# Order of the quaternion-rotation accumulation for the first expert, read directly from PSUM

A Trainium2 kernel in raw Bass, reviewed for correctness before it was run.

## The reference

~~~python
import numpy as np
import jax
import jax.numpy as jnp
def _softmax(x, axis=-1):
    return jax.nn.softmax(x, axis=axis)
def _gelu(x):
    return jax.nn.gelu(x, approximate=True)
def _silu(x):
    return jax.nn.silu(x)
def _sigmoid(x):
    return jax.nn.sigmoid(x)
def _layernorm(x, axis=-1, eps=1e-05):
    m = jnp.mean(x, axis=axis, keepdims=True)
    v = jnp.var(x, axis=axis, keepdims=True)
    return (x - m) / jnp.sqrt(v + eps)
def _scatter_add(tgt, idx, src, axis=0):
    return tgt.at[idx].add(src)
def _segment_sum(src, seg, n):
    return jax.ops.segment_sum(src, seg, n)
kernel_name = 'mk_adaln_ffn_d1_seqx_r2_fff9f0'
def setup_inputs(seed: int=0):
    np.random.seed(seed)
    _w = jnp.asarray
    def _rec_inputs():
        import jax
        import jax.numpy as jnp
        _rk = jax.random.key(seed)
        x = -0.0003929 + 0.9999 * jax.random.normal(jax.random.fold_in(_rk, 1), (4, 1024, 512), jnp.float32)
        _lenS = 1024 - jax.random.randint(jax.random.fold_in(_rk, 7), (4,), 0, max(1, 1024 // 4) + 1, jnp.int32)
        _lenS2 = 1024 - jax.random.randint(jax.random.fold_in(_rk, 8), (4,), 0, max(1, 1024 // 4) + 1, jnp.int32)
        cond_256 = -0.0209273 + 1.04763 * jax.random.normal(jax.random.fold_in(_rk, 11), (4, 128), jnp.float32)
        return (x, cond_256)
    x, cond_256 = _rec_inputs()
    def _L0_cond_setup():
        import jax, jax.numpy as jnp
        import numpy as np
        EPS = 1e-08
        def hamilton(q1, q2):
            w1, x1, y1, z1 = (q1[..., i, :] for i in range(4))
            w2, x2, y2, z2 = (q2[..., i, :] for i in range(4))
            w = w1 * w2 - x1 * x2 - y1 * y2 - z1 * z2
            x = w1 * x2 + x1 * w2 + y1 * z2 - z1 * y2
            y = w1 * y2 - x1 * z2 + y1 * w2 + z1 * x2
            z = w1 * z2 + x1 * y2 - y1 * x2 + z1 * w2
            return jnp.stack([w, x, y, z], axis=-2)
        def _normalize(q):
            return q / jnp.sqrt(jnp.sum(q * q, axis=0, keepdims=True) + EPS)
        key = jax.random.key(seed)
        k1, k2, k3, k4 = jax.random.split(key, 4)
        B, T, d_model = (4, 2048, 512)
        quat_dim = d_model // 4
        x = jax.random.normal(k1, (B, T, d_model), dtype=jnp.float32)
        q_left = jax.random.normal(k2, (4, quat_dim), dtype=jnp.float32)
        q_right = jax.random.normal(k3, (4, quat_dim), dtype=jnp.float32)
        spectral_gate = jax.random.uniform(k4, (1, 1, 1, quat_dim), dtype=jnp.float32)
        return {'x': x, 'q_left': q_left, 'q_right': q_right, 'spectral_gate': spectral_gate}
    _L0_cond_all = _L0_cond_setup()
    _L0_cond_in = {k: v for k, v in _L0_cond_all.items() if k in ('q_right', 'spectral_gate')}
    del _L0_cond_all
    def _L0_ffn_setup():
        import jax, jax.numpy as jnp
        import numpy as np
        E = 8
        K = 2
        D = 512
        H = 2048
        CAP_FACTOR = 1.0
        key = jax.random.key(seed)
        ks = jax.random.split(key, 5)
        x = jax.random.normal(ks[0], (4, 1024, D), jnp.float32)
        gate_w = jax.random.normal(ks[1], (E, D), jnp.float32) * 0.02
        fc1_w = jax.random.normal(ks[2], (E, H, D), jnp.float32) * 0.02
        fc1_b = jnp.zeros((E, 1, H), jnp.float32)
        fc2_w = jax.random.normal(ks[3], (E, H, D), jnp.float32) * 0.02
        fc2_b = jnp.zeros((E, 1, D), jnp.float32)
        return {'x': x, 'gate_w': gate_w, 'fc1_w': fc1_w, 'fc1_b': fc1_b, 'fc2_w': fc2_w, 'fc2_b': fc2_b}
    _L0_ffn_all = _L0_ffn_setup()
    _L0_ffn_in = {k: v for k, v in _L0_ffn_all.items() if k in ('gate_w', 'fc1_w', 'fc1_b', 'fc2_w', 'fc2_b')}
    del _L0_ffn_all
    return {'x': x, 'cond_256': cond_256, 'L0_cond_q_right': _L0_cond_in['q_right'], 'L0_cond_spectral_gate': _L0_cond_in['spectral_gate'], 'L0_ffn_gate_w': _L0_ffn_in['gate_w'], 'L0_ffn_fc1_w': _L0_ffn_in['fc1_w'], 'L0_ffn_fc1_b': _L0_ffn_in['fc1_b'], 'L0_ffn_fc2_w': _L0_ffn_in['fc2_w'], 'L0_ffn_fc2_b': _L0_ffn_in['fc2_b']}
def reference(x, cond_256, L0_cond_q_right, L0_cond_spectral_gate, L0_ffn_gate_w, L0_ffn_fc1_w, L0_ffn_fc1_b, L0_ffn_fc2_w, L0_ffn_fc2_b):
    import jax
    import jax.numpy as jnp
    def _L0_cond_ref(x, q_left, q_right, spectral_gate):
        import jax, jax.numpy as jnp
        import numpy as np
        EPS = 1e-08
        def hamilton(q1, q2):
            w1, x1, y1, z1 = (q1[..., i, :] for i in range(4))
            w2, x2, y2, z2 = (q2[..., i, :] for i in range(4))
            w = w1 * w2 - x1 * x2 - y1 * y2 - z1 * z2
            x = w1 * x2 + x1 * w2 + y1 * z2 - z1 * y2
            y = w1 * y2 - x1 * z2 + y1 * w2 + z1 * x2
            z = w1 * z2 + x1 * y2 - y1 * x2 + z1 * w2
            return jnp.stack([w, x, y, z], axis=-2)
        def _normalize(q):
            return q / jnp.sqrt(jnp.sum(q * q, axis=0, keepdims=True) + EPS)
        B, T, d_model = x.shape
        quat_dim = d_model // 4
        x_quat = x.reshape(B, T, 4, quat_dim)
        x_spectral = jnp.fft.fft(x_quat, axis=1)
        x_filtered = jnp.fft.ifft(x_spectral * spectral_gate, axis=1).real.astype(x.dtype)
        q_left_n = _normalize(q_left)
        q_right_n = _normalize(q_right)
        conj_sign = jnp.array([1.0, -1.0, -1.0, -1.0], dtype=x.dtype)[:, None]
        q_right_conj = q_right_n * conj_sign
        x_right = hamilton(x_filtered, q_right_conj)
        x_rotated = hamilton(q_left_n, x_right)
        return x_rotated.reshape(B, T, d_model)
    def _L0_ffn_ref(x, gate_w, fc1_w, fc1_b, fc2_w, fc2_b):
        import jax, jax.numpy as jnp
        import numpy as np
        E = 8
        K = 2
        D = 512
        H = 2048
        CAP_FACTOR = 1.0
        B, S, Dm = x.shape
        xf = x.reshape(-1, Dm)
        N = xf.shape[0]
        cap = int(K * CAP_FACTOR * ((N + E - 1) // E))
        logits = xf @ gate_w.T
        scores = jax.nn.softmax(logits, axis=-1)
        topv, topi = jax.lax.top_k(scores, K)
        gates = topv / jnp.sum(topv, axis=-1, keepdims=True)
        offset = jnp.zeros((E,), jnp.int32)
        locs = []
        for j in range(K):
            mask = jax.nn.one_hot(topi[:, j], E, dtype=jnp.int32)
            loc_in = jnp.cumsum(mask, axis=0) - 1 + offset[None, :]
            locs.append(jnp.take_along_axis(loc_in, topi[:, j:j + 1], axis=1)[:, 0])
            offset = offset + mask.sum(axis=0)
        loc = jnp.stack(locs, axis=1)
        valid = loc < cap
        flat_idx = jnp.where(valid, topi * cap + loc, 0)
        w = valid.astype(xf.dtype)
        disp = jnp.zeros((E * cap, Dm), xf.dtype)
        disp = disp.at[flat_idx.reshape(-1)].add((xf[:, None, :] * w[:, :, None]).reshape(-1, Dm))
        de = disp.reshape(E, cap, Dm)
        h = jax.nn.relu(jnp.einsum('ecd,ehd->ech', de, fc1_w) + fc1_b)
        eo = jnp.einsum('ech,ehd->ecd', h, fc2_w) + fc2_b
        gathered = eo.reshape(E * cap, Dm)[flat_idx]
        out = jnp.sum(gathered * (gates * w)[:, :, None], axis=1)
        return out.reshape(B, S, Dm)
    x = x + _L0_ffn_ref(_L0_cond_ref(x, cond_256, L0_cond_q_right, L0_cond_spectral_gate), L0_ffn_gate_w, L0_ffn_fc1_w, L0_ffn_fc1_b, L0_ffn_fc2_w, L0_ffn_fc2_b)
    return x
_drawn_inputs = setup_inputs
def setup_inputs(seed=0):
    import zlib
    import numpy as np
    out = dict(_drawn_inputs(seed))
    spreads = {'L0_ffn_fc1_b': (0.0, 0.1), 'L0_ffn_fc2_b': (0.0, 0.1)}
    factors = {}
    for name, (base, spread) in spreads.items():
        noise = np.random.default_rng([zlib.crc32(name.encode()), seed]).standard_normal(out[name].shape)
        drawn = base * np.exp(spread * noise) if base else spread * noise
        out[name] = jnp.asarray(drawn.astype(out[name].dtype))
    for name, factor in factors.items():
        out[name] = (out[name] * factor).astype(out[name].dtype)
    return out
~~~

## The kernel before

This version failed with a data race:

~~~text
PsumBankConflict: PSUM bank conflict (core 0): DVE READ(ps) and the earlier Activation READ(ps) both use PSUM bank 0, partitions 0-31, and nothing orders them: the earlier instruction is Activation instruction #52 and engine DVE is only synchronized with Activation instructions through #49. Two engines may not access one 2048-byte PSUM bank within the same 32-partition quadrant at the same time, reads included and whether or not their bytes overlap (here partitions 0-127 on Activation and 0-127 on DVE): the bank is one single-ported RAM per partition and the hardware does not arbitrate. On trn2 the NEFF runs to completion and NRT reports TRAINIUM_NC_ERROR_TYPE_PSUM_COLLISION (NRT_EXEC_COMPLETED_WITH_ERR, code 1004), a colliding read can return corrupted data and a colliding Activation or DVE write is mostly dropped; measured for every pairing of a PE write, an Activation read or write and a DVE read or write in one block, clean across quadrants and across banks. Order the two with a semaphore wait, or put them on different banks. (neuron-cc's scheduler fences such pairs, in a pass concourse does not run; Tile serializes the accesses to each PSUM bank.)
Prior Instruction I-2633 : ACT Activation out=[dt.float32@yfull_set+3072:[[4096, 128], [1, 256]]] in=[dt.float32@ps_set:[[4096, 128], [1, 256]], 0, dt.float32@rot_set+12:[[16, 128], [1, 1]], 0] func=ActivationFunctionType.Copy  update:S[y0_done]++1
[cut]
~~~

Parts that the change does not touch are left out, as marked.

~~~python
from contextlib import ExitStack
import concourse.bass as bass
from concourse import mybir
F32 = mybir.dt.float32
F32R = mybir.dt.float32r
I32 = mybir.dt.int32
BF16 = mybir.dt.bfloat16
ACT = mybir.ActivationFunctionType
ALU = mybir.AluOpType
X = mybir.AxisListType.X
ds = bass.ds
P = 128
def program(nc, x, cond, q_right, spectral, gate_w, fc1_w, fc1_b, fc2_w, fc2_b, out):
    B, S, D = x.shape
    E, H, _ = fc1_w.shape
    TOKENS = B * S
    TOPK = 2
    CAP = TOPK * (TOKENS // E)
    Q = D // P
    TJ = TOKENS // P
    HT = H // P
    SLAB = 512
    SB = SLAB // P
    BLOCKS = E * CAP // P
    GROUPS = HT // 2
    STEPS = 2 * HT
    UNIT = SLAB // 2
    XC = 4
    CHUNKS = TJ // XC
    XBUF = 4
    LAG = 3
    UNITS = CHUNKS * Q
    JH = TJ // 2
    BLK = 32
    W1_DMAS = P // BLK
    SKIP = 2 * TOKENS
# ... lines 37 to 39 left out
    EO = (4, 0)
# ... lines 41 to 47 left out
    slots_dram = nc.dram_tensor("slots_dram", [2, 2, P, D], F32, kind="Internal").ap()
    gates_dram = nc.dram_tensor("gates_dram", [TOKENS * E, 1], F32, kind="Internal").ap()
    ctx = ExitStack()
    with ctx:
        def sb(name, shape, dt=F32, where=ctx):
            return where.enter_context(nc.sbuf_tensor(name, shape, dt))
        def sem(name):
            return ctx.enter_context(nc.semaphore(name))
# ... lines 56 to 149 left out
        ps = ctx.enter_context(nc.psum_tensor("ps", [P, 8, SLAB], F32))
# ... lines 151 to 184 left out
        cut_out, cut_in, cut_T = sem("cut_out"), sem("cut_in"), sem("cut_T")
        x_T, y0_done, rotated = sem("x_T"), sem("y0_done"), sem("rotated")
        yt_done, yc_hi_ready, yc_ready = sem("yt_done"), sem("yc_hi_ready"), sem("yc_ready")
        p1_done, p2_done, p3_done, p4_done = sem("p1_done"), sem("p2_done"), sem("p3_done"), sem("p4_done")
# ... lines 189 to 207 left out
        def _(sp):
# ... lines 209 to 247 left out
            for e in range(E):
                last = e == E - 1
                for g in range(GROUPS):
                    G, N = e * GROUPS + g, e * STEPS + 2 * g
# ... lines 252 to 263 left out
                for k in range(-2, HT - 2):
                    N = e * STEPS + HT + 2 + k
# ... lines 266 to 272 left out
        def _(pool):
# ... lines 274 to 282 left out
            NEGATIVE = (((0, 1), (0, 2), (0, 3), (1, 2), (2, 3), (3, 1)), ((1, 0), (1, 2), (2, 0), (2, 3), (3, 0), (3, 1)))
# ... lines 284 to 352 left out
        def _(act):
# ... lines 354 to 387 left out
            def y_high(e, slot, made, src):
                act.wait_ge(rotated, 12 * (e + 1))
                if made:
                    act.wait_ge(yt_done, 4 * e + made)
# ... lines 392 to 418 left out
            for u in range(4):
                act.wait_ge(x_T, 2 * (u + 1))
                y0(u, xth[:, 4 * u, :], lambda i: yfull[:, i, u * UNIT:(u + 1) * UNIT])
                if u == 1:
                    take_b1(0)
            act.wait_ge(rotated, 6)
            act.activation(yc_hi[:, B11, :, :], yfull[:, 0:2, 0:SLAB], ACT.Copy).then_inc(yc_hi_ready, 1)
            act.activation(yc_hi[:, B21, :, :], yfull[:, 2:4, 0:SLAB], ACT.Copy).then_inc(yc_hi_ready, 1)
# ... lines 427 to 431 left out
            for e in range(E):
                last = e == E - 1
                keep_p1(e * GROUPS, e * STEPS)
                for g in range(GROUPS):
                    G, N = e * GROUPS + g, e * STEPS + 2 * g
# ... lines 437 to 459 left out
                                   ).then_inc(h_hi_ready, 1)
                    act.wait_ge(c22_done, G + 1)
                    act.activation(s3[:, :], bank, ACT.Relu, bias=b1_now[:, 2 * g + 1:2 * g + 2]).then_inc(c21_kept, 1)
                    if G + 2 < E * GROUPS:
                        w1_high(G + 2)
                for k in range(-2, HT - 2):
                    N = e * STEPS + HT + 2 + k
                    if not last:
                        if k == 0:
                            take_b1(e + 1)
                        if k == 1:
                            y_high(e + 1, B11, 0, yfull[:, 0:2, 0:SLAB])
                        if k == 2:
                            y_high(e + 1, B21, 0, yfull[:, 2:4, 0:SLAB])
                        if k == 5:
                            y_high(e + 1, T2, 3, yfull[:, 0:2, 0:SLAB])
                        if k == 6:
                            y_high(e + 1, T1, 2, yfull[:, 0:2, SLAB:2 * SLAB])
                        if k == 7:
                            y_high(e + 1, T3, 1, t3)
                        if k == 9:
                            y_high(e + 1, B22, 0, yfull[:, 2:4, SLAB:2 * SLAB])
                        if k == 10:
                            y_high(e + 1, T4, 4, yfull[:, 0:2, SLAB:2 * SLAB])
                    if k == -2:
                        act.wait_ge(c12_done, GROUPS * (e + 1))
                    await_step(act, N - 4)
                    act.activation(h_hi[:, N % 4, :], h1[:, N % HT, :], ACT.Relu).then_inc(h_hi_ready, 1)
                    w2_high(N)
        @block.vector
        def _(dve):
            chain = [0]
            def link(ins):
                chain[0] += 1
                ins.then_inc(dve_chain, 1)
                dve.wait_ge(dve_chain, chain[0])
            dve.wait_ge(small_T, 1)
            dve.tensor_copy(gwT[:, :, :].rearrange("p q e -> p (q e)"), gw_ps)
            link(dve.tensor_copy(qq[:, :], small_ps))
            link(dve.tensor_tensor(sq[:, :, :].rearrange("p a q -> p (a q)"), qq[:, 0:2 * Q], qq[:, 0:2 * Q], ALU.mult))
            link(dve.tensor_reduce(nrm[:, 0:2], sq[:, :, :], X, ALU.add))
            dve.tensor_scalar(nrm[:, 0:2], nrm[:, 0:2], 1e-8, None, ALU.add).then_inc(squares_ready, 1)
            dve.wait_ge(norms_ready, 1)
            link(dve.reciprocal(nrm[:, 0:2], nrm[:, 2:4]))
            for a in range(2):
                lastop = dve.tensor_scalar(qn[:, a, :], qq[:, a * Q:(a + 1) * Q], nrm[:, a:a + 1], None, ALU.mult)
            link(lastop)
            MOVES = ((0, slice(0, 4), slice(0, 4)), (1, slice(0, 4, 2), slice(1, 4, 2)), (1, slice(1, 4, 2), slice(0, 4, 2)),
                     (2, slice(0, 2), slice(2, 4)), (2, slice(2, 4), slice(0, 2)), (3, slice(0, 1), slice(3, 4)),
                     (3, slice(1, 2), slice(2, 3)), (3, slice(2, 3), slice(1, 2)), (3, slice(3, 4), slice(0, 1)))
            for i, to, k in MOVES:
                lastop = dve.tensor_copy(spread[:, :, i, to], qn[:, :, k])
            link(lastop)
            dve.wait_ge(signs_ready, 1)
            dve.tensor_tensor(factor[:, 0, :, :], spread[:, 0, :, :], sign[:, 0, :, :], ALU.mult)
            link(dve.scalar_tensor_tensor(factor[:, 1, :, :], spread[:, 1, :, :], qq[:, 2 * Q:2 * Q + 1], sign[:, 1, :, :],
                                          ALU.mult, ALU.mult))
            link(dve.tensor_tensor(rot_terms[:, :, :, :], factor[:, 0, :, :].unsqueeze(2).to_broadcast([P, Q, Q, Q]),
                                   factor[:, 1, :, :].rearrange("p m j -> p j m").unsqueeze(1).to_broadcast([P, Q, Q, Q]),
                                   ALU.mult))
            link(dve.reduce_sum(rot[:, :, :], rot_terms[:, :, :, :], X))
            link(dve.tensor_tensor(grot_terms[:, :, :, :],
                                   rot[:, :, :].rearrange("p i j -> p j i").unsqueeze(2).to_broadcast([P, Q, E, Q]),
                                   gwT[:, :, :].rearrange("p i e -> p e i").unsqueeze(1).to_broadcast([P, Q, E, Q]),
                                   ALU.mult))
            link(dve.reduce_sum(grot[:, :, :], grot_terms[:, :, :, :], X))
            link(dve.tensor_copy(grot_hl[:, :, 0:E], grot[:, :, :]))
            dve.tensor_tensor(grot_hl[:, :, E:2 * E], grot[:, :, :], grot_hl[:, :, 0:E].bitcast(F32), ALU.subtract
                              ).then_inc(grot_ready, 1)
            dve.wait_ge(b1_T, 1)
            dve.tensor_copy(b1T[:, :], b1_ps).then_inc(b1_kept, 1)
            dve.wait_ge(consts_ready, 2)
            dve.tensor_copy(part_f[:, :], part_i[:, :]).then_inc(part_ready, 1)
            dve.tensor_copy(first_f[:, :], first_i[:, :])
            dve.tensor_copy(expert_f[:, :], expert_i[:, :])
            link(dve.tensor_copy(base_f[:, :], base_i[:, :]))
            for u in range(UNITS):
                dve.wait_ge(xT_hi_ready, u + 1)
                dve.tensor_tensor(xT_lo[:, u % XBUF, :], eo[:, u % Q, :], xT_hi[:, u % XBUF, :].bitcast(F32), ALU.subtract
                                  ).then_inc(xT_ready, 1)
            def per_e(ap):
                return ap.unsqueeze(2).to_broadcast([P, TJ, E])
            mx, sm, v1, v2, w1m, w2m, gs, g1, g2 = (st[:, k, :] for k in range(9))
            hot3 = hot[:, :, :, :].rearrange("p k e j -> p (k e) j")
            dve.wait_ge(logits_T, CHUNKS)
            link(dve.tensor_copy(lg_low[:, :, :], logits_hl[:, :, 1, :]))
            link(dve.tensor_tensor(lg[:, :, :], logits_hl[:, :, 0, :], lg_low[:, :, :], ALU.add))
            link(dve.reduce_max(mx, lg[:, :, :], X))
            dve.tensor_tensor(dl[:, :, :], lg[:, :, :], per_e(mx), ALU.subtract).then_inc(shifted, 1)
            dve.wait_ge(exps_ready, 1)
            link(dve.reduce_sum(sm, ex[:, :, :], X))
            link(dve.reciprocal(sm, sm))
            link(dve.tensor_tensor(score[:, :, :], ex[:, :, :], per_e(sm), ALU.mult))
            first_bc = first_f[:, :].unsqueeze(1).to_broadcast([P, TJ, E])
            for k, (v, w) in enumerate(((v1, w1m), (v2, w2m))):
                hot_k = hot[:, k, :, :].rearrange("p e j -> p j e")
                link(dve.reduce_max(v, score[:, :, :], X))
                link(dve.tensor_tensor(wt[:, :, :], score[:, :, :], per_e(v), ALU.is_equal))
                link(dve.tensor_tensor(wt[:, :, :], wt[:, :, :], first_bc, ALU.mult))
                link(dve.reduce_max(w, wt[:, :, :], X))
                link(dve.tensor_tensor(hot_k, wt[:, :, :], per_e(w), ALU.is_equal))
                if k == 0:
                    link(dve.scalar_tensor_tensor(score[:, :, :], hot_k, -2.0, score[:, :, :], ALU.mult, ALU.add))
            dve.wait_ge(consts_ready, 3)
            link(dve.tensor_tensor_scan(cnt[:, :, :].rearrange("p k j -> p (k j)"),
                                        carry[:, :, :].rearrange("p k j -> p (k j)"),
                                        hot[:, :, :, :].rearrange("p k e j -> p (k e j)"), 0.0, ALU.mult, ALU.add))
            dve.tensor_copy(tot[:, :], cnt[:, :, TJ - 1]).then_inc(counts_ready, 1)
            link(dve.tensor_scalar(base_kj[:, :, :], st[:, 4:6, :], -float(CAP), float(E * CAP), ALU.mult, ALU.add))
            dve.wait_ge(ahead_ready, 1)
            link(dve.tensor_tensor(ahead[:, :].rearrange("p (k e) -> p k e", k=TOPK),
                                   ahead_ps.rearrange("p (k e) -> p k e", k=TOPK),
                                   base_f[:, :].unsqueeze(1).to_broadcast([P, TOPK, E]), ALU.add))
            link(dve.tensor_tensor(cnt[:, :, :], cnt[:, :, :], ahead[:, :].unsqueeze(2).to_broadcast([P, TOPK * E, TJ]),
                                   ALU.add))
            link(dve.tensor_tensor(loc[:, :, :], cnt[:, :, :], hot3, ALU.mult))
            link(dve.reduce_sum(slot1[:, :, :], loc[:, :, :].rearrange("p (k e) j -> p k j e", k=TOPK), X))
            link(dve.tensor_tensor(place[:, :, :], slot1[:, :, :], base_kj[:, :, :], ALU.subtract))
            link(dve.scalar_tensor_tensor(slot1[:, :, :], place[:, :, :], float(CAP), slot1[:, :, :], ALU.is_le, ALU.mult))
            link(dve.tensor_scalar(slot_i[:, :], slot1[:, :, :].rearrange("p k j -> p (k j)"), -1.0, None, ALU.add))
            dve.tensor_scalar(q_i[:, :], slot_i[:, :], 7, None, ALU.arith_shift_right)
            link(dve.tensor_scalar(b_i[:, :], slot_i[:, :], P - 1, None, ALU.bitwise_and))
            dve.tensor_copy(q_f[:, :, :].rearrange("p k j -> p (k j)"), q_i[:, :])
            link(dve.tensor_copy(b_f[:, :, :].rearrange("p k j -> p (k j)"), b_i[:, :]))
            for c in range(2 * TOPK):
                k, js = c // 2, slice(c % 2 * JH, (c % 2 + 1) * JH)
                if c >= 2:
                    dve.wait_ge(hots_p_ready, c - 1)
                    dve.wait_ge(hots_ready, c - 1)
                dve.tensor_tensor(hot_t[:, c % 2, :, :], value[:, 0:BLOCKS, js],
                                  q_f[:, k:k + 1, js].to_broadcast([P, BLOCKS, JH]), ALU.is_equal).then_inc(hot_t_ready, 1)
                dve.tensor_tensor(hot_b[:, k, :, js], value[:, :, js], b_f[:, k:k + 1, js].to_broadcast([P, P, JH]),
                                  ALU.is_equal)
                dve.wait_ge(hot_t_ready, c + 1)
                dve.tensor_tensor(hot_q[:, k, 0, :, js], hot_t[:, c % 2, :, :],
                                  j1[:, js].unsqueeze(1).to_broadcast([P, BLOCKS, JH]), ALU.mult).then_inc(hots_ready, 1)
            link(dve.tensor_tensor(gs, v1, v2, ALU.add))
            link(dve.reciprocal(gs, gs))
            dve.tensor_tensor(g1, v1, gs, ALU.mult)
            link(dve.tensor_tensor(g2, v2, gs, ALU.mult))
            dve.tensor_tensor(gm[:, :, :], hot[:, 0, :, :].rearrange("p e j -> p j e"), per_e(g1), ALU.mult)
            link(dve.tensor_tensor(wt[:, :, :], hot[:, 1, :, :].rearrange("p e j -> p j e"), per_e(g2), ALU.mult))
            dve.tensor_tensor(gm[:, :, :], gm[:, :, :], wt[:, :, :], ALU.add).then_inc(gates_ready, 1)
            def turn_w1(G):
                for t in range(2):
                    dve.wait_ge(w1_in[t], 16 * W1_DMAS * (G + 1))
                    to = w1t[:, 2 - 2 * t:4 - 2 * t, :].rearrange("p k n -> p (k n)")
                    dve.transpose(to, w1_raw[:, t, :]).then_inc(w1_T, 1)
            def sum_w1(G, n):
                if n == 0:
                    dve.wait_ge(w1_T, 2 * (G + 1))
                    dve.tensor_tensor(w1t[:, 4, :], w1t[:, 0, :], w1t[:, 1, :], ALU.add).then_inc(w1_sums, 1)
                    dve.tensor_tensor(w1t[:, 6, :], w1t[:, 2, :], w1t[:, 0, :], ALU.subtract).then_inc(w1_sums, 1)
                if n == 1:
                    dve.wait_ge(w1_sums, 4 * G + 1)
                    dve.tensor_tensor(w1t[:, 5, :], w1t[:, 4, :], w1t[:, 2, :], ALU.subtract).then_inc(w1_sums, 1)
                if n == 2:
                    dve.wait_ge(w1_sums, 4 * G + 3)
                    dve.tensor_tensor(w1t[:, 7, :], w1t[:, 3, :], w1t[:, 5, :], ALU.subtract).then_inc(w1_sums, 1)
            def w1_low(G):
                dve.wait_ge(w1_hi_ready, G + 1)
                dve.tensor_tensor(w1c_lo[:, G % 2, :, :], w1t[:, 1:8, :], w1c_hi[:, G % 2, :, :].bitcast(F32),
                                  ALU.subtract).then_inc(w1_ready, 1)
            def w2_low(N):
                dve.wait_ge(w2_hi_ready, N + 1)
                dve.tensor_tensor(w2_lo[:, N % 3, :], w2_raw[:, N % 3, :], w2_hi[:, N % 3, :].bitcast(F32), ALU.subtract
                                  ).then_inc(w2_ready, 1)
            y11, y12 = yfull[:, 0:2, 0:SLAB], yfull[:, 0:2, SLAB:2 * SLAB]
            y21, y22 = yfull[:, 2:4, 0:SLAB], yfull[:, 2:4, SLAB:2 * SLAB]
            def y_sum(e, n):
                if n == 0:
                    dve.wait_ge(rotated, 12 * (e + 1))
                    dve.tensor_tensor(t3, y22, y12, ALU.subtract).then_inc(yt_done, 1)
                if n == 1:
                    dve.tensor_tensor(y12, y12, y11, ALU.subtract).then_inc(yt_done, 1)
                if n == 2:
                    dve.wait_ge(yt_done, 4 * e + 2)
                    dve.tensor_tensor(y11, y22, y12, ALU.subtract).then_inc(yt_done, 1)
                if n == 3:
                    dve.wait_ge(yt_done, 4 * e + 3)
                    dve.tensor_tensor(y12, y21, y11, ALU.subtract).then_inc(yt_done, 1)
            def y_low(e, slot, src):
                dve.wait_ge(yc_hi_ready, 7 * e + slot + 1)
                dve.tensor_tensor(yc_lo[:, slot, :, :], src, yc_hi[:, slot, :, :].bitcast(F32), ALU.subtract
                                  ).then_inc(yc_ready, 1)
            def turn_x(V):
                dve.wait_ge(cut_in, 2 * W1_DMAS * 16 * (V + 1))
                for bb in range(2):
                    dve.transpose(x_turned[:, bb, :, :].rearrange("p q n -> p (q n)"), x_blk[:, bb, :]
                                  ).then_inc(cut_T, 1)
            def rotate(V, j):
                u = V % 4
                dve.wait_ge(y0_done, 4 * (V + 5))
                if j > 1:
                    dve.wait_ge(rotated, 3 * (V + 4) + j - 1)
                for i in range(Q):
                    y = yfull[:, i, u * UNIT:(u + 1) * UNIT].rearrange("p (b n) -> p b n", b=2)
                    ins = dve.scalar_tensor_tensor(y, x_turned[:, :, j, :], rot[:, i, j:j + 1], y, ALU.mult, ALU.add)
                ins.then_inc(rotated, 1)
            def rotate_ps(u):
                for j in range(1, Q):
                    if j > 1:
                        dve.wait_ge(rotated, 3 * u + j - 1)
                    for i in range(Q):
                        if j == 1:
                            dve.wait_ge(y0_done, Q * u + i + 1)
                        y = yfull[:, i, u * UNIT:(u + 1) * UNIT]
                        ins = dve.scalar_tensor_tensor(y, xth[:, 4 * u + j, :], rot[:, i, j:j + 1], y, ALU.mult, ALU.add)
                    ins.then_inc(rotated, 1)
            def low_of(N, full):
                dve.wait_ge(h_hi_ready, N + 1)
                dve.scalar_tensor_tensor(h_lo[:, N % 4, :], full, 0.0, h_hi[:, N % 4, :].bitcast(F32), ALU.max, ALU.subtract
                                         ).then_inc(h_ready, 1)
            def add_b2(s, b):
                if b == 0:
                    dve.wait_ge(rows_in, 32 * SB * (s + 1))
                    dve.wait_ge(b2_in, 16 * (s // 2 + 1))
                dve.scalar_tensor_tensor(rows[:, b, :], b2_bc[:, :], gate_now[:, b:b + 1], rows[:, b, :],
                                         ALU.mult, ALU.add).then_inc(pre_done, 1)
            def add_rows(s):
                for b in range(SB):
                    dve.wait_ge(eo_done, SB * s + b + 1)
                    dve.wait_ge(pre_done, SB * s + b + 1)
                    dve.scalar_tensor_tensor(rows[:, b, :], ps[:, EO[s % 2] + b, :], gate_now[:, b:b + 1],
                                             rows[:, b, :], ALU.mult, ALU.add).then_inc(sums_ready, 1)
            turn_w1(0)
            sum_w1(0, 0)
            sum_w1(0, 1)
            sum_w1(0, 2)
            w1_low(0)
            dve.wait_ge(hots_used, 2 * TOPK)
            link(dve.tensor_copy(j_part[:, :], token_ps[:, 0, :]))
            link(dve.scalar_tensor_tensor(token1[:, :], token_ps[:, 1, :], float(TJ), j_part[:, :], ALU.mult, ALU.add))
            dve.tensor_scalar(gather_row[:, :], token1[:, :], -1.0, 0.0, ALU.add, ALU.max).then_inc(slots_ready, 1)
            dve.tensor_scalar(gate_f[:, :], token1[:, :], -1.0, 0.0, ALU.add, ALU.max)
            link(dve.tensor_scalar(skip[:, :], token1[:, :], 0.0, float(SKIP), ALU.is_equal, ALU.mult))
            dve.scalar_tensor_tensor(gate_row[:, :], gate_f[:, :], float(E), expert_f[:, :], ALU.mult, ALU.add)
            dve.scalar_tensor_tensor(scatter_row[:, :], token1[:, :], -1.0, skip[:, :], ALU.add, ALU.add
                                     ).then_inc(tables_ready, 1)
            turn_w1(1)
            sum_w1(1, 0)
            sum_w1(1, 1)
            sum_w1(1, 2)
            w1_low(1)
            rotate_ps(0)
            rotate_ps(1)
            y_low(0, B11, y11)
            y_low(0, B21, y21)
            rotate_ps(2)
            rotate_ps(3)
            for n in range(3):
                y_sum(0, n)
            y_low(0, T2, y11)
            y_low(0, T1, y12)
            y_sum(0, 3)
            y_low(0, T3, t3)
            y_low(0, B22, y22)
            y_low(0, T4, y12)
            for e in range(E):
                last = e == E - 1
                dve.wait_ge(b1_ready, e + 1)
                for g in range(GROUPS):
                    G, N = e * GROUPS + g, e * STEPS + 2 * g
                    dve.wait_ge(p2_done, G + 1)
                    dve.wait_ge(s1_ready, G + 1)
                    dve.scalar_tensor_tensor(s1[:, :], ps[:, BANK_P2, :], b1_now[:, 2 * g:2 * g + 1], s1[:, :],
                                             ALU.add, ALU.add).then_inc(c11_done, 1)
                    if G >= 1 and G + 1 < E * GROUPS:
                        w1_low(G + 1)
                    low_of(N, s1[:, :])
                    w2_low(N)
                    if not last and g % 2 == 1:
                        turn_x(4 * e + g // 2)
                    dve.wait_ge(p5_done, G + 1)
                    dve.wait_ge(s3_ready, G + 1)
                    dve.scalar_tensor_tensor(h1[:, 2 * g + 1, :], ps[:, BANK_P5, :], b1_now[:, 2 * g + 1:2 * g + 2], s3[:, :],
                                             ALU.add, ALU.add).then_inc(c22_done, 1)
                    if not last and g % 2 == 1:
                        rotate(4 * e + g // 2, 1)
                        rotate(4 * e + g // 2, 2)
                    if not last and g % 2 == 0 and g:
                        rotate(4 * e + g // 2 - 1, 3)
                    w2_low(N + 1)
                    if G + 2 < E * GROUPS:
                        turn_w1(G + 2)
                        sum_w1(G + 2, 0)
                    dve.wait_ge(h_hi_ready, N + 2)
                    dve.wait_ge(c21_kept, G + 1)
                    dve.tensor_tensor(h_lo[:, (N + 1) % 4, :], s3[:, :], h_hi[:, (N + 1) % 4, :].bitcast(F32), ALU.subtract
                                      ).then_inc(h_ready, 1)
                    if G + 2 < E * GROUPS:
                        sum_w1(G + 2, 1)
                    dve.wait_ge(p3_done, G + 1)
                    dve.wait_ge(s2_ready, G + 1)
                    dve.scalar_tensor_tensor(h1[:, 2 * g, :], ps[:, BANK_P5, :], b1_now[:, 2 * g:2 * g + 1], s2[:, :],
                                             ALU.add, ALU.add).then_inc(c12_done, 1)
                    if G + 2 < E * GROUPS:
                        sum_w1(G + 2, 2)
                    if g >= 4:
                        add_b2(2 * e, g - 4)
                if not last:
                    rotate(4 * e + 3, 3)
                for k in range(-2, HT - 2):
                    N = e * STEPS + HT + 2 + k
                    low_of(N, h1[:, N % HT, :])
                    w2_low(N)
                    if k == 0:
                        add_rows(2 * e)
                    if not last:
                        if k == 1:
                            y_sum(e + 1, 0)
                        if k == 2:
                            y_sum(e + 1, 1)
                        if k == 3:
                            y_low(e + 1, B11, y11)
                        if k == 4:
                            y_sum(e + 1, 2)
                        if k == 5:
                            y_low(e + 1, B21, y21)
                        if k == 6:
                            y_low(e + 1, T2, y11)
                        if k == 7:
                            y_low(e + 1, T1, y12)
                        if k == 8:
                            y_low(e + 1, T3, t3)
                            y_sum(e + 1, 3)
                        if k == 10:
                            y_low(e + 1, B22, y22)
                        if k == 11:
                            y_low(e + 1, T4, y12)
                    if k >= HT - 6:
                        add_b2(2 * e + 1, k - (HT - 6))
                add_rows(2 * e + 1)
        @block.tensor
        def _(pe):
            pe.wait_ge(consts_ready, 1)
            pe.wait_ge(small_in, 48)
            pe.wait_ge(gw_in, 16)
            pe.transpose(small_ps, small[0:9, :], ident[0:9, 0:9])
            for q in range(Q):
                ins = pe.transpose(gw_ps[:, q * E:(q + 1) * E], gw_nat[:, q * P:(q + 1) * P], ident[0:E, 0:E])
            ins.then_inc(small_T, 1)
            def take_logits(u):
                bank = hp[0:2 * E, (u // Q) % 2, :]
                q = u % Q
                pe.wait_ge(xT_ready, u + 1)
                if q == 0 and u >= 2 * Q:
                    pe.wait_ge(logitsT_kept, u // Q - 1)
                pe.matmul(bank, grot_hl[:, q, :], xT_hi[:, u % XBUF, :], start=(q == 0), stop=False)
                pe.matmul(bank, grot_hl[:, q, :], xT_lo[:, u % XBUF, :], start=False, stop=(q == Q - 1)).then_inc(xT_used, 1)
            def turn_logits(g):
                pe.wait_ge(logitsT_kept, g + 1)
                for t in range(XC):
                    at = (g * XC + t) * 2 * E
                    ins = pe.transpose(xp_all[:, at:at + 2 * E], logitsT[:, g % 2, t * P:(t + 1) * P],
                                       ident[0:2 * E, 0:2 * E])
                ins.then_inc(logits_T, 1)
            for u in range(UNITS + LAG):
                if u < UNITS:
                    if u < Q:
                        pe.wait_ge(x_in0[u], 16)
                    elif u % Q == 0:
                        pe.wait_ge(x_in[u // Q][0], 16)
                    for t in range(XC):
                        ins = pe.transpose(eo[:, u % Q, t * P:(t + 1) * P],
                                           x_all[:, (u // Q) * XC + t, (u % Q) * P:(u % Q + 1) * P], ident[:, :])
                    ins.then_inc(xT_ps, 1)
                if u == LAG - 1:
                    pe.wait_ge(b1_in, 16)
                    pe.wait_ge(grot_ready, 1)
                    pe.transpose(b1_ps, b1_nat[:, :], ident[:, :]).then_inc(b1_T, 1)
                if u >= LAG:
                    take_logits(u - LAG)
                if u % Q == 1 and u >= 2 * Q:
                    turn_logits(u // Q - 2)
            turn_logits(CHUNKS - 1)
            pe.wait_ge(consts_ready, 3)
            pe.wait_ge(counts_ready, 1)
            pe.matmul(ahead_ps, before[:, :], tot[:, :], start=True, stop=False)
            pe.matmul(ahead_ps[:, E:2 * E], ones[:, :], tot[:, 0:E], start=False, stop=True).then_inc(ahead_ready, 1)
            for c in range(2 * TOPK):
                pe.wait_ge(hots_ready, c + 1)
                pe.wait_ge(hots_p_ready, c + 1)
                for j in range(c % 2 * JH, (c % 2 + 1) * JH):
                    ins = pe.matmul(token_ps, hot_b[:, c // 2, :, j], hot_q[:, c // 2, :, :, j],
                                    start=(c == 0 and j == 0), stop=(c == 2 * TOPK - 1 and j == TJ - 1))
                ins.then_inc(hots_used, 1)
            for b in range(2 * SB):
                pe.wait_ge(x0_in[b], 16)
                for j in range(Q):
                    ins = pe.transpose(xth[:, 4 * (b // 2) + j, b % 2 * P:(b % 2 + 1) * P], x0_rows[:, b, j * P:(j + 1) * P], ident[:, :])
                ins.then_inc(x_T, 1)
            def product(o, y, par, bank, first, last, done):
                for q in range(2):
                    rows_ = slice(q * P, (q + 1) * P)
                    hi, lo = w1c_hi[:, par, o, rows_], w1c_lo[:, par, o, rows_]
                    pe.matmul(bank, hi, yc_hi[:, y, q, :], start=first and q == 0, stop=False, skip_group_check=True)
                    pe.matmul(bank, hi, yc_lo[:, y, q, :], start=False, stop=False, skip_group_check=True)
                    ins = pe.matmul(bank, lo, yc_hi[:, y, q, :], start=False, stop=last and q == 1, skip_group_check=True)
                ins.then_inc(done, 1)
            def fc2(N):
                s, tile, c, w = N // HT, N % HT, N % 4, N % 3
                e = s // 2
                eo_s = ps[:, EO[s % 2]:EO[s % 2] + SB, :]
                pe.wait_ge(w2_ready, N + 1)
# ... lines 865 to 889 left out
            def p1(e, g):
                G = e * GROUPS + g
# ... lines 892 to 899 left out
            for e in range(E):
                p1(e, 0)
                for g in range(GROUPS):
                    G, N = e * GROUPS + g, e * STEPS + 2 * g
# ... lines 904 to 940 left out
_INS = ['x', 'cond_256', 'L0_cond_q_right', 'L0_cond_spectral_gate', 'L0_ffn_gate_w', 'L0_ffn_fc1_w',
        'L0_ffn_fc1_b', 'L0_ffn_fc2_w', 'L0_ffn_fc2_b']
def kernel(**inputs):
# ... lines 944 to 949 left out
    for name in _INS:
        a = _np.ascontiguousarray(inputs[name])
        arrays[f"in_{name}"] = a
        args.append(nc.dram_tensor(f"in_{name}", a.shape, _mybir.dt.from_np(a.dtype), kind="ExternalInput").ap())
    shape = tuple(inputs["x"].shape)
    args.append(nc.dram_tensor("out_0", shape, _mybir.dt.float32, kind="ExternalOutput").ap())
# ... lines 956 to 959 left out
~~~

## The change

For expert 0 the gathered token rows are transposed by TensorE into PSUM. ScalarE forms the first of the four rotation terms, and VectorE adds the other three straight from PSUM into `yfull`. The change makes VectorE take the terms in the order 2, 3, 1. Its first two passes then read the bank that ScalarE is not using, and the term that shares ScalarE's bank comes last, after all four of ScalarE's reads are known to be finished. The work stays overlapped and no semaphore is added.

~~~diff
--- before.py
+++ after.py
@@ -656,13 +656,13 @@
                     y = yfull[:, i, u * UNIT:(u + 1) * UNIT].rearrange("p (b n) -> p b n", b=2)
                     ins = dve.scalar_tensor_tensor(y, x_turned[:, :, j, :], rot[:, i, j:j + 1], y, ALU.mult, ALU.add)
                 ins.then_inc(rotated, 1)
             def rotate_ps(u):
-                for j in range(1, Q):
-                    if j > 1:
-                        dve.wait_ge(rotated, 3 * u + j - 1)
+                for n, j in enumerate((2, 3, 1)):
+                    if n:
+                        dve.wait_ge(rotated, 3 * u + n)
                     for i in range(Q):
-                        if j == 1:
+                        if n == 0:
                             dve.wait_ge(y0_done, Q * u + i + 1)
                         y = yfull[:, i, u * UNIT:(u + 1) * UNIT]
                         ins = dve.scalar_tensor_tensor(y, xth[:, 4 * u + j, :], rot[:, i, j:j + 1], y, ALU.mult, ALU.add)
                     ins.then_inc(rotated, 1)
~~~

## The check

The check is the build for the chip, then a run in the instruction-level simulator with its race detector on. The run must end, and the outputs must be finite and agree with the reference within bounds. The ways it can end:

A. it passes
B. a data race: two accesses to the same memory (SBUF, PSUM or DRAM) that nothing orders, a PSUM bank conflict among them
C. a semaphore race: a wait that different increments can meet, or an increment or clear that is not ordered with a wait and can change what the wait sees
D. deadlock or hang: instructions wait on each other for ever, whether the build finds the cycle, the simulator stops, or the run times out
E. NaN or inf turns up in an output or on the way
F. wrong values: finite, but they differ from the reference by more than the check allows
G. a read of memory that was never written or still holds another tile's data, or an access out of bounds
H. the build refuses the kernel: no space, an operand or instruction that the hardware rules do not allow, or a check of the builder such as low-precision accumulation
I. the chip stops the program with an error

## The review, before the run

**PSUM banks, the main risk.** `ps` is eight banks of 512 floats. `xth[:, 4 * u + j, :]` is a 256-column view, and the earlier report puts entries 0 and 1 both in bank 0. So j=0 and j=1 of unit u lie in bank 2u, and j=2 and j=3 in bank 2u+1. ScalarE's `y0` reads only `xth[:, 4 * u, :]`, four times. The PSUM page of the Trainium skill says two engines may not touch one bank and quadrant together, reads included, so only VectorE's j=1 pass can meet those reads.

- In pass n=0 (j=2), VectorE waits for `y0_done` at `Q * u + i + 1`. At i=0 ScalarE may still be reading bank 2u for i=1..3, but VectorE reads bank 2u+1.
- By i=3 of that pass VectorE has waited for 4u+4, so every bank 2u read of unit u is complete. j=1 runs two passes later in program order and is covered.
- ScalarE may go on to unit u+1, which reads bank 2u+2. VectorE is then in 2u or 2u+1, so the two stay apart.

**TensorE against the readers.** ScalarE waits for `x_T` at 2(u+1), which covers both 128-row blocks of the unit. Both banks are therefore written before the first `y0`, and VectorE inherits this through `y0_done`. Later transposes go to later banks.

**Reuse of the banks by the products.** `EO = (4, 0)` puts slab 0 in banks 4–7 while the group products run, which leaves banks 0–3 for the products. The bank constants are not shown, so this is inferred. `y_low(0, B11, y11)` and `y_low(0, B21, y21)` follow `rotate_ps(1)`, so VectorE has finished banks 0–3 before the first product's operand is ready. ScalarE has finished all four units before `yc_hi_ready` rises. The first fc2 write to banks 4–7 needs `h_ready`, which VectorE raises after `rotate_ps(3)`.

**Earlier tenants.** `token_ps` is read before `slots_ready`. The gather behind `x0_in` should depend on that; the gather code is not shown.

**Semaphore counts.**
- Each unit still adds 3 to `rotated`. Pass n=1 waits for 3u+1 and n=2 for 3u+2, exactly what the preceding passes supply.
- After units 0 and 1 the count is 6, matching ScalarE's `act.wait_ge(rotated, 6)`. After four units it is 12, matching `y_sum(0, 0)` and `y_high`.
- `rotate(V, 2)` at V=0 waits for 13, which is 12 plus its own j=1 pass.
- `y0_done` reaches 16 for expert 0. `rotate(0, ·)` waits for 20, one further unit of four.
- In the code shown, only VectorE raises `rotated`.

**Read-modify-write of `yfull`.** Each i has its own slice. Passes over one slice are separated by the wait on the previous pass's last instruction, and VectorE runs in order. ScalarE's write of slice i is covered in pass n=0, now under `if n == 0`, so the guard moved with the first pass. Had it stayed on `j == 1`, the first pass would have been unguarded.

**Deadlock.** VectorE stops at `y_low(0, B11, …)` until ScalarE has done all four `y0` units. Those need `x_T`, and the visible TensorE transpose loop waits only on `x0_in`. ScalarE then needs `rotated` at 6, which is already supplied. No cycle is visible.

**Operands and numerics.** Each `scalar_tensor_tensor` has one PSUM input, one SBUF input and a per-partition scalar, with the same shapes as before. `rot[:, i, j:j + 1]` and `xth[:, 4 * u + j, :]` use the same j, so every term is added once. Only fp32 rounding order changes. Routing comes from `grot`, not from these sums, so expert choices cannot move.

**Least trusted place.** The first product's bank and waits in the hidden part of `p1` matter most. The earlier run stopped at unit 0 of `rotate_ps`, so the handover from `xth` to the products may never have run under the race detector.

Chances: A 82%, B 8%, C 1%, D 2%, E 1%, F 3%, G 1%, H 1%, I 1%.

Forecast: A.

## The result

The version failed with a data race.

~~~text
RaceCondition: Single-core race (core 0)
WRITE(yfull) without proper synchronization with prior op READ(yfull) which is DVE instruction #189, but this WRITE is only synchronized with DVE instructions through #187.
Prior Instruction I-5651 : DVE TensorTensor wait:S[yc_hi_ready]>=4 out=[dt.float32r@yc_lo_set+3072:[[7168, 128], [1, 1024]]] in=[dt.float32@yfull_set+512:[[4096, 128], [1024, 2], [1, 512]], dt.float32@yc_hi_set+3072:[[7168, 128], [1, 1024]]] op=AluOpType.subtract  update:S[yc_ready]++1
Current Instruction I-5653 : DVE TensorTensor wait:S[yt_done]>=3 out=[dt.float32@yfull_set+512:[[4096, 128], [1024, 2], [1, 512]]] in=[dt.float32@yfull_set+2048:[[4096, 128], [1024, 2], [1, 512]], dt.float32@yfull_set:[[4096, 128], [1024, 2], [1, 512]]] op=AluOpType.subtract  update:S[yt_done]++1
~~~

## The repair

A later version passed the same check. Against the failing version:

~~~diff
--- before.py
+++ after.py
@@ -595,18 +595,20 @@
                                   j1[:, js].unsqueeze(1).to_broadcast([P, BLOCKS, JH]), ALU.mult).then_inc(hots_ready, 1)
             link(dve.tensor_tensor(gs, v1, v2, ALU.add))
             link(dve.reciprocal(gs, gs))
             dve.tensor_tensor(g1, v1, gs, ALU.mult)
             link(dve.tensor_tensor(g2, v2, gs, ALU.mult))
             dve.tensor_tensor(gm[:, :, :], hot[:, 0, :, :].rearrange("p e j -> p j e"), per_e(g1), ALU.mult)
             link(dve.tensor_tensor(wt[:, :, :], hot[:, 1, :, :].rearrange("p e j -> p j e"), per_e(g2), ALU.mult))
             dve.tensor_tensor(gm[:, :, :], gm[:, :, :], wt[:, :, :], ALU.add).then_inc(gates_ready, 1)
             def turn_w1(G):
+                if G:
+                    dve.wait_ge(w1_ready, G)
                 for t in range(2):
                     dve.wait_ge(w1_in[t], 16 * W1_DMAS * (G + 1))
                     to = w1t[:, 2 - 2 * t:4 - 2 * t, :].rearrange("p k n -> p (k n)")
                     dve.transpose(to, w1_raw[:, t, :]).then_inc(w1_T, 1)
             def sum_w1(G, n):
                 if n == 0:
                     dve.wait_ge(w1_T, 2 * (G + 1))
                     dve.tensor_tensor(w1t[:, 4, :], w1t[:, 0, :], w1t[:, 1, :], ALU.add).then_inc(w1_sums, 1)
                     dve.tensor_tensor(w1t[:, 6, :], w1t[:, 2, :], w1t[:, 0, :], ALU.subtract).then_inc(w1_sums, 1)
@@ -625,30 +627,35 @@
                 dve.tensor_tensor(w2_lo[:, N % 3, :], w2_raw[:, N % 3, :], w2_hi[:, N % 3, :].bitcast(F32), ALU.subtract
                                   ).then_inc(w2_ready, 1)
             y11, y12 = yfull[:, 0:2, 0:SLAB], yfull[:, 0:2, SLAB:2 * SLAB]
             y21, y22 = yfull[:, 2:4, 0:SLAB], yfull[:, 2:4, SLAB:2 * SLAB]
             def y_sum(e, n):
                 if n == 0:
                     dve.wait_ge(rotated, 12 * (e + 1))
                     dve.tensor_tensor(t3, y22, y12, ALU.subtract).then_inc(yt_done, 1)
                 if n == 1:
+                    dve.wait_ge(yt_done, 4 * e + 1)
                     dve.tensor_tensor(y12, y12, y11, ALU.subtract).then_inc(yt_done, 1)
                 if n == 2:
                     dve.wait_ge(yt_done, 4 * e + 2)
+                    dve.wait_ge(yc_ready, 7 * e + B11 + 1)
                     dve.tensor_tensor(y11, y22, y12, ALU.subtract).then_inc(yt_done, 1)
                 if n == 3:
                     dve.wait_ge(yt_done, 4 * e + 3)
+                    dve.wait_ge(yc_ready, 7 * e + T1 + 1)
                     dve.tensor_tensor(y12, y21, y11, ALU.subtract).then_inc(yt_done, 1)
             def y_low(e, slot, src):
                 dve.wait_ge(yc_hi_ready, 7 * e + slot + 1)
                 dve.tensor_tensor(yc_lo[:, slot, :, :], src, yc_hi[:, slot, :, :].bitcast(F32), ALU.subtract
                                   ).then_inc(yc_ready, 1)
             def turn_x(V):
+                dve.wait_ge(rotated, 3 * (V + 4))
+                dve.wait_ge(yc_ready, 7 * (V // 4 + 1))
                 dve.wait_ge(cut_in, 2 * W1_DMAS * 16 * (V + 1))
                 for bb in range(2):
                     dve.transpose(x_turned[:, bb, :, :].rearrange("p q n -> p (q n)"), x_blk[:, bb, :]
                                   ).then_inc(cut_T, 1)
             def rotate(V, j):
                 u = V % 4
                 dve.wait_ge(y0_done, 4 * (V + 5))
                 if j > 1:
                     dve.wait_ge(rotated, 3 * (V + 4) + j - 1)
~~~

## Which parts matter

Each of these was run through the same check:

- the repair without its part at lines 634 to 634 (from `dve.tensor_tensor(y12, y12, y11, ALU.subtract).then_inc(yt_done, 1)`) of the failing version: passed the check
- the repair without its part at lines 646 to 646 (from `dve.wait_ge(cut_in, 2 * W1_DMAS * 16 * (V + 1))`) of the failing version: passed the check
- only the part of the repair at lines 640 to 640 (from `dve.tensor_tensor(y12, y21, y11, ALU.subtract).then_inc(yt_done, 1)`) of the failing version: failed with a data race ("RaceCondition: Single-core race (core 0) / WRITE(w1t) without proper synchronization with prior op READ(w1t) which is DVE instruction #232, but this WRITE is only synchronized with DVE instructions through #231. / Prior Instruction I-5740 : DVE TensorTensor wait:S[w1_hi_ready]>=4 out=[dt.float32r@w1c_lo_set+1792:[[3584, 128], [1, 1792]]] in=[dt.float32@w1t_set+256:[[2048, 128], [1, 1792]], dt.float32@w1c_hi_set+1792:[[3584, 128], [1, 1792]]] op=AluOpType.subtract  update:S[w1_ready]++1")
- the repair without its part at lines 604 to 604 (from `for t in range(2):`) of the failing version: failed with a data race ("RaceCondition: Single-core race (core 0) / WRITE(w1t) without proper synchronization with prior op READ(w1t) which is DVE instruction #232, but this WRITE is only synchronized with DVE instructions through #231. / Prior Instruction I-5744 : DVE TensorTensor wait:S[w1_hi_ready]>=4 out=[dt.float32r@w1c_lo_set+1792:[[3584, 128], [1, 1792]]] in=[dt.float32@w1t_set+256:[[2048, 128], [1, 1792]], dt.float32@w1c_hi_set+1792:[[3584, 128], [1, 1792]]] op=AluOpType.subtract  update:S[w1_ready]++1")
- only the part of the repair at lines 604 to 604 (from `for t in range(2):`) of the failing version: failed with a data race, as before
- only the part of the repair at lines 634 to 634 (from `dve.tensor_tensor(y12, y12, y11, ALU.subtract).then_inc(yt_done, 1)`) of the failing version: failed with a data race, as before

## Why

**The fault.** VectorE overwrites `y12` while nothing shows that its own earlier read of `y12` has finished. The lines are in the set-up for expert 0, which the change did not touch:

- `y_sum(0, n)` for n = 0, 1, 2
- `y_low(0, T2, y11)`
- `y_low(0, T1, y12)`
- `y_sum(0, 3)`

**Matching the message.** The prior instruction waits for `yc_hi_ready` at 4 and writes `yc_lo_set+3072`. Both give slot 3, and its input `yfull_set+512` is `yfull[:, 0:2, SLAB:2 * SLAB]`, that is `y12`. It is `y_low(0, T1, y12)`. The current instruction waits for `yt_done` at 3, reads `y21` (offset 2048) and `y11` (offset 0), and writes offset 512. It is `y_sum(0, 3)`, whose line is `dve.tensor_tensor(y12, y21, y11, ALU.subtract).then_inc(yt_done, 1)`.

**The arithmetic.** `yt_done` reaches 3 when `y_sum(0, 2)` completes. Two VectorE instructions follow that one: the T2 read, then the T1 read. If the T1 read is #189, then #188 is T2 and #187 is `y_sum(0, 2)`. The wait for 3 therefore proves completion through #187 and says nothing of #189. This is a write after a read on one engine, with no wait that covers the read, and here the race detector did not count queue order as completion.

The PSUM change itself held in this run. The failing instruction stands after all four `rotate_ps` calls in VectorE's order, and no bank conflict came before it. The older version stopped earlier, on the bank conflict.

**What removes it.** At line 640 the repair adds `dve.wait_ge(yc_ready, 7 * e + T1 + 1)`. For expert 0 that is 4, the count reached when the T1 `y_low` completes. The write now follows the read through a semaphore, so this is a real ordering. With only this part, the `yfull` message is gone and a second race of the same kind appears on `w1t`.

**The second race.** The prior read there waits for `w1_hi_ready` at 4, so it is `w1_low(3)`, issued in the trip with G = 2. The next code that writes `w1t` is `turn_w1(4)` in the same trip. The repair's `dve.wait_ge(w1_ready, G)` makes it wait for 4, the count that `w1_low(3)` supplies. The odd trip before (G = 1) is safe in the code: `rotate(0, 2)` waits on `rotated` raised by `rotate(0, 1)`, which comes after `w1_low(2)`. In the G = 2 trip the only `rotate` call waits on an increment from the previous trip. The repair without this part fails on `w1t`, and this part alone still fails with a data race.

**What the check does not need.** The repair passes without line 634 (the wait in n == 1), and passes without line 646 (the two waits in `turn_x`). Leaving out both at once is not run.

**Unsettled.**
- The n == 2 wait, `dve.wait_ge(yc_ready, 7 * e + B11 + 1)`, was never tested apart. For expert 0 it is redundant, since `yt_done` at 2 is raised after `y_low(0, B11, y11)`. For later experts the B11 read (k == 3) comes after the increment to `4 * e + 2` (k == 2) and before the write (k == 4), so it may matter.
- Why the checker accepts `y_sum`'s n == 1 write of `y12` directly after the n == 0 read is not shown. That instruction also reads `y12` itself.
- A repair of lines 604 and 640 alone is not run.

## On a chip

Nothing shown measures this case: the stale results in the VectorE page of the Trainium skill are reads after writes on one engine, while this is a write after a read. Another page gives VectorE a strict FIFO queue, and both instructions walk `y12` with the same pattern, so harm on a chip looks unlikely, but no run or page settles it.

## The review in hindsight

The forecast of A was wrong; B got 8%. What failed is an omission. The step "Passes over one slice are separated by the wait on the previous pass's last instruction, and VectorE runs in order." concerns `rotate_ps`, and the run raised nothing against it, but the section on `yfull` stops there. The next VectorE lines read and overwrite the same slices. `y_sum` was checked only for its `rotated` count of 12, never for what its writes overwrite.

The printed code showed the gap. `link` makes VectorE wait on its own semaphore after an instruction, and `y_sum` waits on its own `yt_done`, so same-engine order was being made explicit elsewhere. Listing `y_sum(0, 2)`, `y_low(0, T2, y11)`, `y_low(0, T1, y12)`, `y_sum(0, 3)` and asking which increment the wait for 3 proves would have ended at the first of the four. The `w1_low` then `turn_w1` pair calls for the same question, though several waits stand between the two and part of the code behind those waits is not printed.

The review noted that the earlier run had stopped at unit 0, but used this only for the handover to the products. Its bank analysis agrees with the run, which got through all four `rotate_ps` calls with no bank conflict.

## What to carry to other kernels

In a hand-synchronised kernel, check same-engine reuse too: when an instruction overwrites a buffer that an earlier instruction of the same engine read, find the wait whose count is reached only after that read has completed, or an explicit drain between the two. A wait on a neighbouring semaphore says nothing of reads issued after the instruction that raised it, and here two reads stood after it. When a change clears the first error of a run, audit the unchanged code that the run had not reached. One race of this kind suggests others: here a second on `w1t` stood behind the first.
